# A change to a kernel

A Trainium2 kernel in raw Bass. Each change is traced through the code before it is run; then its result is given, and at the end why.

## The inputs

From the reference program:

~~~python
kernel_name = 'mk_xattn_seq_d2_seqx_r4_78b9ad'
~~~

The reference program's inputs, by name, type and shape:

~~~text
x: float32 [16, 128, 512]
ctx_2048: float32 [16, 128, 512]
L0_xattn_ln1_w: float32 [512]
L0_xattn_ln1_b: float32 [512]
L0_xattn_ln2_w: float32 [512]
L0_xattn_ln2_b: float32 [512]
L0_xattn_maa_x: float32 [512]
L0_xattn_maa_w1: float32 [512, 160]
L0_xattn_maa_w2: float32 [5, 32, 512]
L0_xattn_maa_stack: float32 [5, 512]
L0_xattn_time_decay: float32 [512]
L0_xattn_decay_w1: float32 [512, 64]
L0_xattn_decay_w2: float32 [64, 512]
L0_xattn_faaaa: float32 [32, 16]
L0_xattn_Wr: float32 [512, 512]
L0_xattn_Wk: float32 [512, 512]
L0_xattn_Wv: float32 [512, 512]
L0_xattn_Wg: float32 [512, 512]
L0_xattn_Wo: float32 [512, 512]
L0_xattn_gn_w: float32 [512]
L0_xattn_gn_b: float32 [512]
L0_xattn_ffn_maa_k: float32 [512]
L0_xattn_ffn_maa_r: float32 [512]
L0_xattn_ffn_Wk: float32 [512, 512]
L0_xattn_ffn_Wr: float32 [512, 512]
L0_xattn_ffn_Wv: float32 [512, 512]
L1_xattn_ln1_scale: float32 [512]
L1_xattn_ln1_offset: float32 [512]
L1_xattn_wq1: float32 [512, 2048]
L1_xattn_bq1: float32 [2048]
L1_xattn_wk1: float32 [512, 2048]
L1_xattn_bk1: float32 [2048]
L1_xattn_wv1: float32 [512, 2048]
L1_xattn_bv1: float32 [2048]
L1_xattn_wo1: float32 [2048, 512]
L1_xattn_bo1: float32 [512]
L1_xattn_bias_k1: float32 [1, 1, 16, 128]
L1_xattn_bias_v1: float32 [1, 1, 16, 128]
L1_xattn_ln2_scale: float32 [512]
L1_xattn_ln2_offset: float32 [512]
L1_xattn_wq2: float32 [512, 2048]
L1_xattn_bq2: float32 [2048]
L1_xattn_wk2: float32 [512, 2048]
L1_xattn_bk2: float32 [2048]
L1_xattn_wv2: float32 [512, 2048]
L1_xattn_bv2: float32 [2048]
L1_xattn_wo2: float32 [2048, 512]
L1_xattn_bo2: float32 [512]
L1_xattn_bias_k2: float32 [1, 1, 16, 128]
L1_xattn_bias_v2: float32 [1, 1, 16, 128]
L1_xattn_ln_mlp_scale: float32 [512]
L1_xattn_ln_mlp_offset: float32 [512]
L1_xattn_w_fc1: float32 [512, 2048]
L1_xattn_b_fc1: float32 [2048]
L1_xattn_w_fc2: float32 [2048, 512]
L1_xattn_b_fc2: float32 [512]
~~~

## The kernel

This version passes the check below. Parts that the changes do not touch are left out, as marked.

~~~python
import math
from contextlib import ExitStack
import numpy as np
import concourse.bass as bass
from concourse import mybir
ALU = mybir.AluOpType
ACT = mybir.ActivationFunctionType
AX = mybir.AxisListType.X
F32 = mybir.dt.float32
FR = mybir.dt.float32r
P = 128
B, L, E = 16, 128, 512
EC = E // P
NQ = B // 4
QT = 4 * L
HS = 16
EPS = 1e-5
NH, KD = 16, 128
# ... lines 19 to 26 left out
class Steps:
    def __init__(self, engine, sem, base=0):
        self.engine, self.sem, self.base, self.n = engine, sem, base, 0
    def link(self, instruction):
        self.n += 1
        instruction.then_inc(self.sem, 1)
        self.engine.wait_ge(self.sem, self.base + self.n)
def mm3(pe, out, lhs, rhs, first, last):
    pe.matmul(out, lhs[0], rhs[0], start=first, stop=False)
    pe.matmul(out, lhs[0], rhs[1], start=False, stop=False)
    return pe.matmul(out, lhs[1], rhs[0], start=False, stop=last)
# ... lines 38 to 52 left out
def time_mix(nc, io, x2, common):
    MIX = [None, 1, 2, 0, 3, 4]
    STEPS = 32
    with ExitStack() as ctx:
# ... lines 57 to 68 left out
        wv, wk, wr = [raw[:, j * EC:(j + 1) * EC, :] for j in range(3)]
# ... lines 70 to 156 left out
        def _(sp):
# ... lines 158 to 163 left out
            sp.dma_start(wv[:], io["l0w"][0]).then_inc(wv_in, 16)
# ... lines 165 to 196 left out
            for w, (full, count) in enumerate(((v_full, NQ * 4), (k_full, NQ * 4), (r_full, NQ * 4))):
                sp.wait_ge(full, count)
                sp.dma_start((wv, wk, wr)[w], io["l0w"][5 + w]).then_inc(cm_first_in, 16)
# ... lines 200 to 274 left out
        def _(act):
# ... lines 276 to 278 left out
            def norm_apply(q, b):
                if b == 0:
                    act.wait_ge(ln_step, q * 6 + 6)
                act.activation(xa[:, b, :], xq[:, b, :], ACT.Identity, bias=shiftb[:, b:b + 1],
                               scale=rstd[:, b:b + 1]).then_inc(xn0_ready, 1)
# ... lines 284 to 288 left out
            def attended(q, f):
                act.wait_ge(rs_used, q * STEPS + 8 * (f + 1))
                if f < 3:
                    act.wait_ge(bonus_full, q * 4 + (f + 2))
                act.activation(h5[:], mx[f % 2][:], ACT.Copy).then_inc(att_ready, 1)
# ... lines 294 to 319 left out
            def body(q, first, last=False):
# ... lines 321 to 377 left out
                for t in range(STEPS):
# ... lines 379 to 383 left out
                    for f in range(EC):
# ... lines 385 to 395 left out
                        if t == 8 * f + 10:
                            attended(q, f)
# ... lines 398 to 401 left out
                        if not last and t == (20, 22, 24, 28)[f]:
                            norm_apply(q + 1, f)
                    if not last and t == 15:
                        roots(q + 1)
            def joint(q):
# ... lines 407 to 410 left out
                attended(q, 3)
# ... lines 412 to 414 left out
            def closing(q):
                attended(q, 3)
# ... lines 417 to 420 left out
            for b in range(4):
                norm_apply(0, b)
# ... lines 423 to 428 left out
            with act.Fori(1, NQ - 1) as q:
# ... lines 430 to 434 left out
        def _(v):
            def norm_stats(q, b):
                if b == 0:
                    v.wait_ge(x_in[0], q * 48 + 48)
                elif b == 3:
                    v.wait_ge(x_in[1], q * 16 + 16)
                v.bn_stats(stats[:, b, :], xq[:, b, :]).then_inc(ln_step, 1)
# ... lines 442 to 503 left out
            def body(q, first, last=False):
                for c in range(EC):
                    mix(q, 4, c, first)
                    if first:
                        norm_stats(q + 1, c)
# ... lines 509 to 513 left out
                for t in range(STEPS):
# ... lines 515 to 532 left out
                    if not last and t == 17:
                        norm_scale(q + 1)
                    if not last and t == 18:
                        norm_shift(q + 1)
            def joint(q):
                more = q + 2 < NQ
                if more:
                    norm_stats(q + 2, 0)
                    norm_stats(q + 2, 1)
# ... lines 542 to 545 left out
                if more:
                    norm_stats(q + 2, 2)
                    norm_stats(q + 2, 3)
# ... lines 549 to 566 left out
            for b in range(4):
                norm_stats(0, b)
# ... lines 569 to 593 left out
        def _(pe):
# ... lines 595 to 661 left out
            def body(q, first):
# ... lines 663 to 673 left out
                def spread(t):
# ... lines 675 to 691 left out
                    else:
                        for part in (v_hi, v_lo):
                            for e in range(2):
                                k = 32 * (2 * (t % 2) + e)
                                ins = pe.matmul(vb[:, 2 * (t % 2) + e, :], spread_r[k:k + 32, u, :], part[k:k + 32, g % 2, :],
                                                start=part is v_hi, stop=part is v_lo)
# ... lines 698 to 703 left out
                def value(f, chunks):
# ... lines 705 to 714 left out
                    project(wv, xv, f, chunks, v_full)
# ... lines 716 to 889 left out
            with pe.Fori(1, NQ - 1) as q:
# ... lines 891 to 894 left out
def channel_mix(nc, io, x2, x3, common, early):
    with ExitStack() as ctx:
# ... lines 897 to 924 left out
        x_in, res_in, added = sem("x_in"), sem("res_in"), sem("added")
# ... lines 926 to 934 left out
        def _(sp):
            sp.wait_ge(x2_out, NQ * 16 + 16)
            def load_and_store(q, more):
# ... lines 938 to 942 left out
                if not more:
# ... lines 944 to 946 left out
                    sp.dma_start(early["sv"][:], io["wv"][0]).then_inc(early["wv_in"], 16)
                    sp.dma_start(early["hv"][:], io["head_vec"]).then_inc(early["const_in"], 16)
                    sp.dma_start(early["bvr"][:], io["bvb"][0]).then_inc(early["dv_in"], 16)
                sp.wait_ge(added, q * 4 + 4)
                sp.dma_start(x3[bass.ds(q * 4, 4)].rearrange("b t e -> t b e"), xres[:]).then_inc(x3_out, 16)
            with sp.Fori(0, NQ - 1) as q:
# ... lines 953 to 958 left out
        def _(act):
# ... lines 960 to 994 left out
            with act.Fori(0, NQ - 1) as q:
# ... lines 996 to 1004 left out
        def _(v):
# ... lines 1006 to 1059 left out
            def add(q):
                v.wait_ge(res_in, q * 16 + 16)
                for b in range(4):
# ... lines 1063 to 1066 left out
                    v.tensor_tensor(xres[:, b, :], xres[:, b, :], gy[:, b, :], ALU.add).then_inc(added, 1)
# ... lines 1068 to 1074 left out
            with v.Fori(0, NQ - 1) as q:
# ... lines 1076 to 1086 left out
        def _(pe):
# ... lines 1088 to 1093 left out
            def keys(q, read=None):
                for f in range(EC):
                    if read is not None:
# ... lines 1097 to 1109 left out
            def values(q):
# ... lines 1111 to 1126 left out
            with pe.Fori(0, NQ - 1) as q:
# ... lines 1128 to 1132 left out
                values(q)
                keys(q + 1, q * 4)
            receptances(NQ - 1)
            values(NQ - 1)
def cross_attend(nc, io, x3, out, common, early):
    HT = 8
    G = NH // 2
# ... lines 1140 to 1146 left out
    with ExitStack() as ctx:
# ... lines 1148 to 1154 left out
        hv, sk, sv, bvr = early["hv"], early["sk"], early["sv"], early["bvr"]
# ... lines 1156 to 1167 left out
        wq, wk, wv = two("wq", [P, EC, 256]), two("wk", [P, EC, 256]), two("wv", [P, EC, 256])
# ... lines 1169 to 1176 left out
        cT = [two("ct%d" % i, [P, QT]) for i in range(2)]
# ... lines 1178 to 1182 left out
        dv = sb("dv", [P, 256])
        ps = ctx.enter_context(nc.psum_tensor("ca_ps", [P, 8, QT], F32))
        const_in, dv_in, wk_in, wv_in, c_in = [early[n] for n in ("const_in", "dv_in", "wk_in", "wv_in", "c_in")]
        x3_out = common["x3_out"]
        bo_in, dv_ready = sem("bo_in"), sem("dv_ready")
        x_in = [sem("x_in%d" % quad) for quad in range(2)]
        out_done = sem("out_done")
        c_hi, c_split = sem("c_hi"), sem("c_split")
        wq_in, wo_in = sem("wq_in"), sem("wo_in")
        wq_hi, wk_hi, wv_hi, wo_hi = sem("wq_hi"), sem("wk_hi"), sem("wv_hi"), sem("wo_hi")
        wq_split, wk_split, wv_split, wo_split = sem("wq_split"), sem("wk_split"), sem("wv_split"), sem("wo_split")
        bn_done, stats_ready, std_ready, xn0_ready = sem("bn_done"), sem("stats_ready"), sem("std_ready"), sem("xn0_ready")
        rstd_done, lnT_full, lh_dve, lh_act, h_hi, h_split = (sem("rstd_done"), sem("lnT_full"), sem("lh_dve"), sem("lh_act"),
                                                              sem("h_hi"), sem("h_split"))
        bo_added = sem("bo_added")
        q_full, k_full, v_full, o_full = sem("q_full"), sem("k_full"), sem("v_full"), sem("o_full")
        q_out, k_out, v_out, o_out, kcol = sem("q_out"), sem("k_out"), sem("v_out"), sem("o_out"), sem("kcol")
        sc_full, mx_done, max_done, exp_done = sem("sc_full"), sem("mx_done"), sem("max_done"), sem("exp_done")
        rs_done, norm_done = sem("rs_done"), sem("norm_done")
        blocks_ready, pv_full, ct_hi, ct_split = sem("blocks_ready"), sem("pv_full"), sem("ct_hi"), sem("ct_split")
        blocks_out = [sem("blocks_out%d" % hd) for hd in range(2)]
        pt_in = [sem("pt_in%d" % hd) for hd in range(2)]
        act_waited = sem("act_waited")
        fc1_full, gelu_ready, u_hi, u_split = sem("fc1_full"), sem("gelu_ready"), sem("u_hi"), sem("u_split")
        class Unit:
            def __init__(self, h, st, g, quad):
                self.h, self.st, self.g, self.quad = h, st, g, quad
                self.n = g * 2 + ((h * 2 + st) * 16 + quad)
                self.wq = g + (h * 24 + st * 8)
# ... lines 1212 to 1217 stand in the diff
                self.m = g * 2 + (h * 16 + quad)
                self.wq = g + (h * 24 + 16)
                self.o = g * 2 + (h * 48 + 32 + quad)
                self.ln = (h * 3 + 2) * 2 + quad
# ... lines 1222 to 1230 stand in the diff
                slot(MlpUnit(h, g, 0), MlpUnit(h, g, 1), None)
            slot(MlpUnit(h, G - 2, 1), MlpUnit(h, G - 1, 0), None)
            slot(MlpUnit(h, G - 1, 0), MlpUnit(h, G - 1, 1), Unit(1, 0, 0, 0) if h == 0 else None)
        def whole(engine, first, second, slot, turn, mlp_turn, mlp_second, mlp_slot, mlp_last):
            first()
            for h in range(2):
                second(Unit(h, 0, 0, 0), Unit(h, 0, 0, 1))
                units(engine, h, 0, slot)
                turn(Unit(h, 0, G - 1, 1), Unit(h, 1, 0, 0))
                second(Unit(h, 1, 0, 0), Unit(h, 1, 0, 1))
                units(engine, h, 1, slot)
                mlp_turn(Unit(h, 1, G - 1, 1), Unit(1, 0, 0, 0) if h == 0 else None, MlpUnit(h, 0, 0))
                mlp_second(MlpUnit(h, 0, 0), MlpUnit(h, 0, 1))
                mlp_units(engine, h, mlp_slot)
                mlp_last(MlpUnit(h, G - 1, 1), Unit(1, 0, 0, 0) if h == 0 else None)
        def wait_apart(act):
            act.sem_inc(act_waited, 1)
        def head_col(U, kind, hd):
            return hv[:, bass.ds(U.g * 2 + ((U.st * 5 + HV[kind]) * NH + hd), 1)]
        block = ctx.enter_context(nc.Block())
        @block.sync
        def _(sp):
            def ctx_in(h, quad):
                t0 = h * HT * L + quad * QT
                sp.dma_start(xres[1][:, quad * 4:quad * 4 + 4, :], io["ctxT"][:, :, t0:t0 + QT]).then_inc(c_in[quad], 16)
            def res_in(h, quad):
                b = h * HT + quad * 4
                sp.dma_start(xres[h][:, quad * 4:quad * 4 + 4, :], x3[b:b + 4].rearrange("b t e -> t b e")).then_inc(x_in[quad], 16)
            def res_out(h, quad):
                b = h * HT + quad * 4
                sp.wait_ge(o_out, 4 * (h * 48 + 46 + quad) + 4)
# ... lines 1262 to 1271 left out
            def probs(h, i, quad):
                for hd in range(2):
                    probs_across(Unit(h, i // 8, i % 8, quad), hd)
            res_in(0, 0)
            sp.wait_ge(x3_out, NQ * 16 + 16)
            sp.dma_start(sq[:], io["wq"][0]).then_inc(wq_in, 16)
# ... lines 1278 to 1280 left out
            for h in range(2):
                for i in range(16):
# ... lines 1283 to 1290 left out
                    if more:
                        sp.wait_ge(wv_split, kv + 1)
                        sp.dma_start(sv[:], io["wv"][(kv + 1) % 16]).then_inc(wv_in, 16)
# ... lines 1294 to 1296 left out
                    sp.dma_start(sq[:], io["wq"][i + 1]).then_inc(wq_in, 16)
# ... lines 1298 to 1306 left out
                for i in range(16, 24):
# ... lines 1308 to 1312 left out
                    sp.dma_start(sq[:], io["wq"][(i + 1) % 24]).then_inc(wq_in, 16)
# ... lines 1314 to 1320 left out
        def _(gp):
# ... lines 1322 to 1326 left out
            def add_bo(h, st, quad):
                gp.wait_ge(xn0_ready, ((h * 3 + st) * 2 + quad) * 4 + 4)
                for b in range(quad * 4, quad * 4 + 4):
                    ins = gp.tensor_tensor(xres[h][:, b, :], xres[h][:, b, :], bo[:, st, :], ALU.add)
# ... lines 1331 to 1345 left out
        def _(act):
            def split_q(i, k):
                act.wait_ge(wq_in, (i + 1) * 16)
                act.activation(wq[0][:, :, k * P:(k + 1) * P], sq[:, :, k * P:(k + 1) * P], ACT.Copy).then_inc(wq_hi, 1)
            def split_one(w, raw, w_in, w_hi, i):
                act.wait_ge(w_in, (i + 1) * 16)
                act.activation(w[0][:], raw[:], ACT.Copy).then_inc(w_hi, 1)
# ... lines 1353 to 1361 left out
            def exps(A, hd):
                act.wait_ge(max_done, A.n * 2 + (hd + 1))
                for b in range(4):
                    o = (b % 2) * KW
                    ins = act.activation(pr[hd][:, b, :], ps[:, BANK_SC + b // 2, o:o + KW], ACT.Exp,
                                         bias=nbs[hd][:, b:b + 1], scale=SCALE, accum_out=sms[hd][:, b:b + 1])
                ins.then_inc(exp_done, 1)
            def context_hi(A, hd):
                act.wait_ge(pv_full, A.n * 2 + (hd + 1))
                wait_apart(act)
                act.activation(cT[hd][0][:], ps[:, CTX_BANKS[hd], :], ACT.Identity, bias=head_col(A, "bias_v", hd)).then_inc(ct_hi, 1)
# ... lines 1373 to 1375 left out
            def norm_hi(ln, st, quad):
                act.wait_ge(lnT_full, ln + 1)
                for c in (2, 3):
                    w, b_ = VEC["s%d" % (st + 1)] + c, VEC["o%d" % (st + 1)] + c
# ... lines 1380 to 1391 left out
            def first():
                C = Unit(0, 0, 0, 0)
                split_one(wk, sk, wk_in, wk_hi, 0)
# ... lines 1395 to 1397 left out
                split_one(wv, sv, wv_in, wv_hi, 0)
# ... lines 1399 to 1406 left out
                query_out(C, 0, BANK_Q)
                query_out(C, 1, BANK_K)
            def second(A, C):
                exps(A, 0)
                key_out(C, 0)
                split_one(wo, so, wo_in, wo_hi, C.wq)
                exps(A, 1)
                key_out(C, 1)
                roots(C.ln)
                split_one(wk, sk, wk_in, wk_hi, C.wkv + 1)
                context_hi(A, 0)
                context_hi(A, 1)
                norm_hi(C.ln, C.st, 1)
                query_out(C, 0, BANK_Q)
                split_q(C.wq + 1, 0)
                query_out(C, 1, BANK_K)
                split_q(C.wq + 1, 1)
            def slot(A, C):
                exps(A, 0)
                query_out(C, 0, BANK_Q)
                if C.quad == 0:
                    split_one(wv, sv, wv_in, wv_hi, C.wkv)
                else:
                    split_one(wo, so, wo_in, wo_hi, C.wq)
                key_out(C, 0)
                exps(A, 1)
                query_out(C, 1, BANK_Q)
                if C.quad == 1:
                    split_q(C.wq + 1, 0)
# ... lines 1436 to 1445 stand in the diff
                split_one(wv, sv, wv_in, wv_hi, C.wkv)
                exps(A, 1)
                key_out(C, 1)
                roots(C.ln)
                context_hi(A, 0)
                context_hi(A, 1)
                norm_hi(C.ln, C.st, 0)
                query_out(C, 0, BANK_Q)
                query_out(C, 1, BANK_K)
# ... lines 1455 to 1466 stand in the diff
                context_hi(A, 1)
                norm_hi(M.ln, 2, 0)
            def gelus(M, k):
                act.wait_ge(fc1_full, M.m * 2 + (k + 1))
                if not (isinstance(M.g, int) and M.m == 0 and k == 0):
                    act.wait_ge(u_split, M.m * 2 + (k - 1))
                wait_apart(act)
                act.activation(gelu[:, k, :], ps[:, M.banks[k], :], ACT.Gelu,
                               bias=hv[:, bass.ds(M.g * 2 + (10 * NH + k), 1)]).then_inc(gelu_ready, 1)
                act.wait_ge(gelu_ready, M.m * 2 + (k + 1))
                act.activation(M.u[k][0][:], gelu[:, k, :], ACT.Copy).then_inc(u_hi, 1)
            def mlp_second(B, M):
                act.wait_ge(o_full, B.o * 4)
                split_one(wo, so, wo_in, wo_hi, M.wq)
                roots(M.ln)
                gelus(B, 0)
                gelus(B, 1)
                norm_hi(M.ln, 2, 1)
                gelus(M, 0)
                split_q(M.wq + 1, 0)
                gelus(M, 1)
                split_q(M.wq + 1, 1)
                if M.h == 0:
                    ctx_hi(3)
            def mlp_slot(B, M, C):
                if C is not None:
                    roots(C.ln)
                if M.quad == 1:
                    act.wait_ge(o_full, B.o * 4)
                    split_one(wo, so, wo_in, wo_hi, M.wq)
                for k in range(2):
                    gelus(M, k)
                    if M.quad == 1:
                        split_q(M.wq + 1, k)
            def mlp_last(B, C):
                if C is not None:
# ... lines 1503 to 1505 left out
            whole(act, first, second, slot, turn, mlp_turn, mlp_second, mlp_slot, mlp_last)
        @block.vector
        def _(v):
            def split_q(i, k):
                v.wait_ge(wq_hi, i * 2 + (k + 1))
                v.tensor_tensor(wq[1][:, :, k * P:(k + 1) * P], sq[:, :, k * P:(k + 1) * P], wq[0][:, :, k * P:(k + 1) * P],
                                ALU.subtract).then_inc(wq_split, 1)
            def split_one(w, raw, w_hi, w_split, i):
                v.wait_ge(w_hi, i + 1)
                v.tensor_tensor(w[1][:], raw[:], w[0][:], ALU.subtract).then_inc(w_split, 1)
            def value_out(C, i):
                v.wait_ge(v_full, C.n * 2 + (i + 1))
                v.wait_ge(dv_ready, C.wkv + 1)
                v.tensor_tensor(vT[C.quad][:, 2 * i:2 * i + 2, :], ps[:, BANK_O + i, :].rearrange("p (b m) -> p b m", b=2),
                                dv[:].rearrange("p (a m) -> p a m", a=1).broadcast_to([P, 2, 256]), ALU.subtract).then_inc(v_out, 1)
            def key_col(C, hd):
                v.wait_ge(k_full, C.n * 2 + (hd + 1))
                col = (C.st * 5 + HV["bias_k"]) * NH + hd
                v.tensor_scalar(kT[hd][:, :, L:KW], hv[:, bass.ds(C.g * 2 + col, 1)].rearrange("p (a b) -> p a b", b=1).broadcast_to([P, 4, 1]),
                                1.0, None, ALU.mult).then_inc(kcol, 1)
            def row_max(A, hd):
                v.wait_ge(sc_full, A.n * 2 + (hd + 1))
                sc = ps[:, BANK_SC:BANK_SC + 2, 0:2 * KW].rearrange("p a (b k) -> p a b k", b=2)
                v.tensor_reduce(mxs[hd][:].rearrange("p (a b) -> p a b", a=2), sc, AX, ALU.max).then_inc(mx_done, 1)
                v.wait_ge(mx_done, A.n * 2 + (hd + 1))
                v.tensor_scalar(nbs[hd][:], mxs[hd][:], -SCALE, None, ALU.mult).then_inc(max_done, 1)
            def normalise(A, hd):
                v.wait_ge(exp_done, A.n * 2 + (hd + 1))
                v.reciprocal(rss[hd][:], sms[hd][:]).then_inc(rs_done, 1)
                v.wait_ge(rs_done, A.n * 2 + (hd + 1))
                v.tensor_tensor(pr[hd][:, :, 0:L], pr[hd][:, :, 0:L],
                                rss[hd][:].rearrange("p (a b) -> p a b", b=1).broadcast_to([P, 4, L]), ALU.mult).then_inc(norm_done, 1)
                v.wait_ge(norm_done, A.n * 2 + (hd + 1))
                v.wait_ge(blocks_out[hd], A.n * 16)
                v.transpose(pb[hd][:].rearrange("p j b s -> p b j s"), pr[hd][:, :, 0:L].rearrange("p b (j s) -> p b j s", s=TB)).then_inc(blocks_ready, 1)
            def context_lo(A, hd):
                v.wait_ge(ct_hi, A.n * 2 + (hd + 1))
                v.scalar_tensor_tensor(out=cT[hd][1][:], in0=ps[:, CTX_BANKS[hd], :], scalar=head_col(A, "bias_v", hd),
                                       in1=cT[hd][0][:], op0=ALU.add, op1=ALU.subtract).then_inc(ct_split, 1)
            def add_output(U, b):
                v.wait_ge(bo_added, U.ln + 1)
                v.wait_ge(o_full, U.o * 4 + (b + 1))
                v.tensor_tensor(xres[U.h][:, U.quad * 4 + b, :], xres[U.h][:, U.quad * 4 + b, :], ps[:, BANK_O + b % 2, :],
                                ALU.add).then_inc(o_out, 1)
            def batch_stats(h, quad, batches):
                for b in batches:
                    v.bn_stats(stats[:, b, :], xres[h][:, quad * 4 + b, :]).then_inc(bn_done, 1)
            def joined_stats(ln):
                v.wait_ge(bn_done, ln * 4 + 4)
                v.memset(rstd[:, :], 1.0)
                for b in range(4):
                    ins = v.bn_aggr(mv[:, b, :], stats[:, b, :])
                ins.then_inc(stats_ready, 1)
            def norm_stats(ln, h, quad):
                batch_stats(h, quad, range(4))
                joined_stats(ln)
            def norm_apply(ln, h, quad):
                v.wait_ge(std_ready, ln + 1)
                v.reciprocal(rstd[:, :], std[:, :]).then_inc(rstd_done, 1)
                v.wait_ge(rstd_done, ln + 1)
                if ln > 0:
                    v.wait_ge(h_split, ln * 4)
# ... lines 1568 to 1580 stand in the diff
                                    ALU.subtract).then_inc(h_split, 1)
            def ctx_lo(n):
                v.wait_ge(c_hi, n + 4)
                quad = n % 2
                v.tensor_tensor(c2[1][:, :, quad * QT:(quad + 1) * QT], xres[1][:, quad * 4:quad * 4 + 4, :],
                                c2[0][:, :, quad * QT:(quad + 1) * QT], ALU.subtract).then_inc(c_split, 1)
            def first():
                C = Unit(0, 0, 0, 0)
                split_one(wk, sk, wk_hi, wk_split, 0)
                for c in range(EC):
                    v.wait_ge(c_hi, c + 1)
                    v.tensor_tensor(c2[1][:, c, 0:QT], xres[1][:, c, :], c2[0][:, c, 0:QT], ALU.subtract).then_inc(c_split, 1)
                split_one(wv, sv, wv_hi, wv_split, 0)
                v.wait_ge(x_in[0], 16)
                norm_stats(0, 0, 0)
                v.wait_ge(const_in, 16)
                key_col(C, 0)
                norm_apply(0, 0, 0)
                key_col(C, 1)
                split_q(0, 0)
                split_q(0, 1)
                ctx_lo(1)
                value_out(C, 0)
                value_out(C, 1)
                norm_lo(0, 0, 0, None)
                v.wait_ge(x_in[1], 16)
            def second(A, C):
                row_max(A, 0)
                if C.h == 1 and C.st == 0:
                    v.wait_ge(x_in[1], 32)
                if C.st == 1:
                    v.wait_ge(o_out, A.o * 4)
                batch_stats(C.h, 1, (0, 1))
                normalise(A, 0)
                row_max(A, 1)
                batch_stats(C.h, 1, (2, 3))
                normalise(A, 1)
                joined_stats(C.ln)
                split_one(wo, so, wo_hi, wo_split, C.wq)
                norm_apply(C.ln, C.h, 1)
                value_out(C, 0)
                split_one(wk, sk, wk_hi, wk_split, C.wkv + 1)
                value_out(C, 1)
                context_lo(A, 0)
                context_lo(A, 1)
                norm_lo(C.ln, C.st, 1, A)
                split_q(C.wq + 1, 0)
                split_q(C.wq + 1, 1)
            def slot(A, C):
                row_max(A, 0)
                normalise(A, 0)
                row_max(A, 1)
                if C.quad == 0:
                    key_col(C, 0)
                    split_one(wv, sv, wv_hi, wv_split, C.wkv)
                else:
                    split_one(wo, so, wo_hi, wo_split, C.wq)
                normalise(A, 1)
                if C.quad == 1:
                    split_q(C.wq + 1, 0)
                else:
# ... lines 1642 to 1647 stand in the diff
                    split_one(wk, sk, wk_hi, wk_split, C.wkv + 1)
                context_lo(A, 1)
# ... lines 1650 to 1655 stand in the diff
                batch_stats(C.h, 0, (0, 1))
                normalise(A, 0)
                row_max(A, 1)
                split_one(wv, sv, wv_hi, wv_split, C.wkv)
                normalise(A, 1)
                batch_stats(C.h, 0, (2, 3))
                joined_stats(C.ln)
                key_col(C, 0)
                key_col(C, 1)
                norm_apply(C.ln, C.h, 0)
                value_out(C, 0)
                value_out(C, 1)
                context_lo(A, 0)
                context_lo(A, 1)
                norm_lo(C.ln, C.st, 0, A)
            def gelu_lo(M, k):
# ... lines 1672 to 1697 stand in the diff
            def mlp_second(B, M):
                v.wait_ge(o_out, B.o * 4)
                norm_stats(M.ln, M.h, 1)
                split_one(wo, so, wo_hi, wo_split, M.wq)
                norm_apply(M.ln, M.h, 1)
                gelu_lo(B, 0)
                gelu_lo(B, 1)
                norm_lo(M.ln, 2, 1, B)
                gelu_lo(M, 0)
                split_q(M.wq + 1, 0)
                gelu_lo(M, 1)
                split_q(M.wq + 1, 1)
                if M.h == 0:
                    ctx_lo(3)
            def mlp_slot(B, M, C):
                if C is not None:
                    v.wait_ge(x_in[0], 32)
                    norm_stats(C.ln, C.h, 0)
                if M.quad == 1:
                    split_one(wo, so, wo_hi, wo_split, M.wq)
                gelu_lo(M, 0)
                if M.quad == 1:
                    split_q(M.wq + 1, 0)
                add_output(B, 0)
                gelu_lo(M, 1)
                if M.quad == 1:
                    split_q(M.wq + 1, 1)
                for b in range(1, 4):
                    add_output(B, b)
                if C is not None:
                    norm_apply(C.ln, C.h, 0)
            def mlp_last(B, C):
                if C is not None:
                    norm_lo(C.ln, 0, 0, B)
                else:
                    for b in range(4):
                        add_output(B, b)
            v.memset(std[:], 1.0)
            whole(v, first, second, slot, turn, mlp_turn, mlp_second, mlp_slot, mlp_last)
        @block.tensor
        def _(pe):
            def query(C, hd, bank):
                pe.wait_ge(q_out, C.n * 2 + (hd if bank == BANK_Q else 0))
                pe.wait_ge(wq_split, C.wq * 2 + (hd + 1))
                for c in range(EC):
                    if isinstance(C.g, int) and C.g == 0:
                        pe.wait_ge(h_split, C.ln * 4 + (c + 1))
                    ins = mm3(pe, ps[:, bank, :], [t[:, c, hd * P:(hd + 1) * P] for t in wq],
                              [t[:, c, C.quad * QT:(C.quad + 1) * QT] for t in h2], c == 0, c == EC - 1)
                ins.then_inc(q_full, 1)
            def key(C, hd, chunks=range(EC)):
                if 0 in chunks:
                    pe.wait_ge(k_out, C.n * 2 + hd)
                    pe.wait_ge(wk_split, C.wkv + 1)
# ... lines 1752 to 1754 left out
                if EC - 1 in chunks:
                    ins.then_inc(k_full, 1)
            def value(C, i, outs, parts=(0, 1)):
                if 0 in parts:
                    pe.wait_ge(o_out, outs)
                    pe.wait_ge(wv_split, C.wkv + 1)
                for b in parts:
                    t0 = C.quad * QT + (i * 2 + b) * L
                    for c in range(EC):
                        ins = mm3(pe, ps[:, BANK_O + i, b * 256:(b + 1) * 256], [t[:, c, t0:t0 + L] for t in c2],
                                  [t[:, c, :] for t in wv], c == 0, c == EC - 1)
                if 1 in parts:
                    ins.then_inc(v_full, 1)
            def scores(A, hd):
                pe.wait_ge(q_out, A.n * 2 + (hd + 1))
                pe.wait_ge(k_out, A.n * 2 + (hd + 1))
                pe.wait_ge(kcol, A.wkv * 2 + (hd + 1))
                pe.wait_ge(exp_done, A.n * 2 + hd)
                for b in range(4):
                    o = (b % 2) * KW
                    ins = pe.matmul(ps[:, BANK_SC + b // 2, o:o + KW], qT[hd][:, b * L:(b + 1) * L], kT[hd][:, b, :],
                                    start=True, stop=True)
                ins.then_inc(sc_full, 1)
            def context(A, hd):
                pe.wait_ge(pt_in[hd], A.n * 16 + 16)
                pe.wait_ge(v_out, A.n * 2 + 2)
                if not (isinstance(A.g, int) and A.n == 0):
                    pe.wait_ge(ct_split, A.n * 2 + (hd - 1))
                for b in range(4):
# ... lines 1784 to 1792 stand in the diff
                        pe.wait_ge(o_out, U.o * 4 + (b - 1))
                    for k in range(2):
                        if values is not None and b == 0:
                            pe.wait_ge(ct_split, U.n * 2 + (k + 1))
# ... lines 1797 to 1804 stand in the diff
                for b in range(4):
                    pe.wait_ge(xn0_ready, ln * 4 + (b + 1))
                    for c in range(EC):
                        ins = pe.transpose(ps[:, LN_BANKS[c], b * P:(b + 1) * P], lt[:, b, c * P:(c + 1) * P], ident[:])
                ins.then_inc(lnT_full, 1)
            def first():
                C = Unit(0, 0, 0, 0)
                for c in range(EC):
                    pe.wait_ge(c_split, c + 1)
                    key(C, 0, (c,))
                key(C, 1)
                value(C, 0, 0)
                value(C, 1, 0)
                pe.wait_ge(const_in, 16)
                norm_transpose(0, 0, 2)
                query(C, 0, BANK_Q)
                query(C, 1, BANK_K)
                pe.wait_ge(c_split, 5)
            def passing(A, C):
                scores(A, 0)
                pe.wait_ge(q_out, C.n * 2)
                key(C, 0)
                scores(A, 1)
                key(C, 1)
                value(C, 0, A.o * 4 - 1 if C.n > 1 else 0)
                value(C, 1, A.o * 4 if C.n > 1 else 0)
                context(A, 0)
                context(A, 1)
                pe.wait_ge(exp_done, A.n * 2 + 2)
                norm_transpose(C.ln, C.n * 2, C.n * 2 + 2)
                attended(A, C.n * 2 + 2)
                query(C, 0, BANK_Q)
                query(C, 1, BANK_K)
            def second(A, C):
                if C.h == 1 and C.st == 0:
                    pe.wait_ge(c_split, 7)
                passing(A, C)
            def slot(A, C):
                scores(A, 0)
                query(C, 0, BANK_Q)
                key(C, 0)
                scores(A, 1)
# ... lines 1847 to 1855 stand in the diff
                passing(A, C)
            def hidden(M, k):
                pe.wait_ge(wq_split, M.wq * 2 + (k + 1))
                for c in range(EC):
                    if isinstance(M.g, int) and M.g == 0:
                        pe.wait_ge(h_split, M.ln * 4 + (c + 1))
                    ins = mm3(pe, ps[:, M.banks[k], :], [t[:, c, k * P:(k + 1) * P] for t in wq],
                              [t[:, c, M.quad * QT:(M.quad + 1) * QT] for t in h2], c == 0, c == EC - 1)
                ins.then_inc(fc1_full, 1)
            def mlp_out(B):
# ... lines 1866 to 1891 stand in the diff
                norm_transpose(M.ln, M.h * 64 + 64, M.h * 62 + 66)
                mlp_out(B)
                hidden(M, 0)
                hidden(M, 1)
            def mlp_slot(B, M, C):
                for k in range(2):
                    pe.wait_ge(gelu_ready, M.m * 2 + (k - 3))
                    hidden(M, k)
                mlp_out(B)
            def mlp_last(B, C):
                if C is not None:
                    pe.wait_ge(gelu_ready, B.m * 2 + 2)
                    norm_transpose(C.ln, C.n * 2, C.n * 2 + 2)
                mlp_out(B)
                if C is not None:
                    query(C, 0, BANK_Q)
                    query(C, 1, BANK_K)
            whole(pe, first, second, slot, turn, mlp_turn, mlp_second, mlp_slot, mlp_last)
def build(nc, io, out):
    x2 = nc.dram_tensor("x2_dram", (B, L, E), F32, kind="Internal").ap()
    x3 = nc.dram_tensor("x3_dram", (B, L, E), F32, kind="Internal").ap()
    with ExitStack() as whole:
        def sb(n, s, d=F32):
            return whole.enter_context(nc.sbuf_tensor(n, s, d))
        def sem(n):
            return whole.enter_context(nc.semaphore(n))
        common = {"vec": sb("vec", [P, NV]), "ident": sb("ident", [P, P]), "eps": sb("eps", [P, 1]),
                  "prev0": sb("prev0", [P, EC, B]), "xq": sb("xq", [P, 4, E]), "xres": sb("xres", [P, 4, E]),
                  "raw": sb("raw", [P, 3 * EC, E]), "cm_first_in": sem("cm_first_in"),
                  "x2_out": sem("x2_out"), "x3_out": sem("x3_out")}
        time_mix(nc, io, x2, common)
        early = {"hv": sb("ca_hv", [P, 11 * NH]), "ctx": sb("ca_xres1", [P, 8, E]), "sk": sb("ca_sk", [P, EC, 256]),
                 "sv": sb("ca_sv", [P, EC, 256]), "bvr": sb("ca_bvr", [P, 2, 256]),
# ... lines 1925 to 1933 left out
def layouts(i):
# ... lines 1935 to 1967 left out
    a["l0w"] = np.stack([w_tiles(w, E)[0] for w in l0w.values()])
# ... lines 1969 to 1978 left out
    a["wq"] = np.concatenate(q + [q[0][0:1]])
    a["wk"] = np.concatenate([w_tiles(i[p + n], 256) for n in ("wk1", "wk2")])
    a["wv"] = np.concatenate([w_tiles(i[p + n], 256) for n in ("wv1", "wv2")])
# ... lines 1982 to 1995 left out
~~~

## The check

Each version is built for the chip and then run in the instruction-level simulator with its race detector on. The run must end, and the outputs must be finite and agree with the reference within bounds. A version can fail by a data race, a semaphore race, a deadlock, NaN or inf, wrong values, a read of memory that it has not written, or a refusal by the build. The simulator fills memory that was never written with NaN and refuses most reads of bytes that still belong to an earlier tile.

## Change 1, to the kernel above

~~~diff
--- before.py
+++ after.py
@@ -1212,6 +1212,7 @@
                 self.wkv = g + (h * 16 + st * 8)
                 self.o = g * 2 + (h * 48 + st * 16 + quad)
                 self.ln = (h * 3 + st) * 2 + quad
+                self.last = isinstance(g, int) and (h, st, g, quad) == (1, 1, G - 1, 1)
         class MlpUnit:
             def __init__(self, h, g, quad):
                 self.h, self.g, self.quad = h, g, quad
@@ -1222,9 +1223,13 @@
                 self.banks = FC_BANKS[quad]
                 self.u = cT if quad else uT
         def units(engine, h, st, slot):
-            with engine.Fori(1, G) as g:
+            peeled = int((h, st) == (1, 1))
+            with engine.Fori(1, G - peeled) as g:
                 slot(Unit(h, st, g - 1, 1), Unit(h, st, g, 0))
                 slot(Unit(h, st, g, 0), Unit(h, st, g, 1))
+            if peeled:
+                slot(Unit(h, st, G - 2, 1), Unit(h, st, G - 1, 0))
+                slot(Unit(h, st, G - 1, 0), Unit(h, st, G - 1, 1))
         def mlp_units(engine, h, slot):
             with engine.Fori(1, G - 1) as g:
                 slot(MlpUnit(h, g - 1, 1), MlpUnit(h, g, 0), None)
@@ -1436,10 +1441,14 @@
                 key_out(C, 1)
                 if C.quad == 1:
                     split_q(C.wq + 1, 1)
+                if C.last:
+                    exps(C, 0)
                 context_hi(A, 0)
-                if C.quad == 1:
+                if C.quad == 1 and not C.last:
                     split_one(wk, sk, wk_in, wk_hi, C.wkv + 1)
                 context_hi(A, 1)
+                if C.last:
+                    exps(C, 1)
             def turn(A, C):
                 exps(A, 0)
                 key_out(C, 0)
@@ -1455,12 +1464,10 @@
             def mlp_turn(A, C, M):
                 if C is not None:
                     ctx_hi(2)
-                exps(A, 0)
-                if C is not None:
+                    exps(A, 0)
                     key_out(C, 0)
                     split_one(wv, sv, wv_in, wv_hi, C.wkv)
-                exps(A, 1)
-                if C is not None:
+                    exps(A, 1)
                     key_out(C, 1)
                 roots(M.ln)
                 context_hi(A, 0)
@@ -1568,13 +1575,13 @@
                 for b in range(4):
                     v.tensor_scalar(lt[:, b, :], xres[h][:, quad * 4 + b, :], mv[:, b, 0:1], rstd[:, b:b + 1], ALU.subtract,
                                     ALU.mult).then_inc(xn0_ready, 1)
-            def norm_lo(ln, st, quad, U):
+            def norm_lo(ln, st, quad, U, added=0):
                 v.wait_ge(lnT_full, ln + 1)
                 for c in (0, 1):
                     w, b_ = VEC["s%d" % (st + 1)] + c, VEC["o%d" % (st + 1)] + c
                     v.tensor_scalar(lt[:, c, :], ps[:, LN_BANKS[c], :], vec[:, w:w + 1], vec[:, b_:b_ + 1], ALU.mult, ALU.add).then_inc(lh_dve, 1)
                 for c in range(EC):
-                    if U is not None:
+                    if U is not None and c >= added:
                         add_output(U, c)
                     v.wait_ge(h_hi, ln * 4 + (c + 1))
                     v.tensor_tensor(h2[1][:, c, quad * QT:(quad + 1) * QT], lt[:, c, :], h2[0][:, c, quad * QT:(quad + 1) * QT],
@@ -1642,6 +1649,9 @@
                     key_col(C, 1)
                 if C.quad == 1:
                     split_q(C.wq + 1, 1)
+                if C.last:
+                    last_unit(A, C)
+                    return
                 context_lo(A, 0)
                 value_out(C, 0)
                 if C.quad == 1:
@@ -1650,6 +1660,21 @@
                 value_out(C, 1)
                 for b in range(4):
                     add_output(A, b)
+            def last_unit(A, C):
+                value_out(C, 0)
+                row_max(C, 0)
+                normalise(C, 0)
+                context_lo(A, 0)
+                context_lo(A, 1)
+                row_max(C, 1)
+                value_out(C, 1)
+                add_output(A, 0)
+                normalise(C, 1)
+                add_output(A, 1)
+                v.wait_ge(o_out, A.o * 4 + 2)
+                batch_stats(A.h, 0, (0, 1))
+                add_output(A, 2)
+                add_output(A, 3)
             def turn(A, C):
                 row_max(A, 0)
                 v.wait_ge(o_out, A.o * 4)
@@ -1672,26 +1697,30 @@
                 v.wait_ge(u_hi, M.m * 2 + (k + 1))
                 v.tensor_tensor(M.u[k][1][:], gelu[:, k, :], M.u[k][0][:], ALU.subtract).then_inc(u_split, 1)
             def mlp_turn(A, C, M):
+                if C is None:
+                    v.wait_ge(o_out, A.o * 4)
+                    batch_stats(M.h, 0, (2, 3))
+                    joined_stats(M.ln)
+                    norm_apply(M.ln, M.h, 0)
+                    context_lo(A, 0)
+                    context_lo(A, 1)
+                    add_output(A, 0)
+                    add_output(A, 1)
+                    norm_lo(M.ln, 2, 0, A, 2)
+                    return
                 row_max(A, 0)
-                if C is not None:
-                    ctx_lo(2)
+                ctx_lo(2)
                 v.wait_ge(o_out, A.o * 4)
-                if C is None:
-                    norm_stats(M.ln, M.h, 0)
                 normalise(A, 0)
                 row_max(A, 1)
-                if C is not None:
-                    split_one(wv, sv, wv_hi, wv_split, C.wkv)
+                split_one(wv, sv, wv_hi, wv_split, C.wkv)
                 normalise(A, 1)
-                if C is not None:
-                    norm_stats(M.ln, M.h, 0)
-                if C is not None:
-                    key_col(C, 0)
-                    key_col(C, 1)
+                norm_stats(M.ln, M.h, 0)
+                key_col(C, 0)
+                key_col(C, 1)
                 norm_apply(M.ln, M.h, 0)
-                if C is not None:
-                    value_out(C, 0)
-                    value_out(C, 1)
+                value_out(C, 0)
+                value_out(C, 1)
                 context_lo(A, 0)
                 context_lo(A, 1)
                 norm_lo(M.ln, 2, 0, A)
@@ -1784,9 +1813,9 @@
                     ins = pe.matmul(ps[:, CTX_BANKS[hd], b * L:(b + 1) * L], vT[A.quad][:, b, hd * P:(hd + 1) * P],
                                     pT[hd].rearrange("p (i b s) -> p b i s", i=4, b=4)[:, b], start=True, stop=True)
                 ins.then_inc(pv_full, 1)
-            def outputs(U, lhs, w, values=None):
+            def outputs(U, lhs, w, values=None, batches=range(4)):
                 pe.wait_ge(wo_split, w + 1)
-                for b in range(4):
+                for b in batches:
                     if values is not None and b < 2:
                         pe.wait_ge(v_out, values + (b - 1))
                     if b > 0 or not (isinstance(U.g, int) and U.o == 0):
@@ -1797,8 +1826,8 @@
                         ins = mm3(pe, ps[:, BANK_O + b % 2, :], [t[:, b * L:(b + 1) * L] for t in lhs[k]],
                                   [t[:, k, :] for t in wo], k == 0, k == 1)
                     ins.then_inc(o_full, 1)
-            def attended(A, values):
-                outputs(A, cT, A.wq, values)
+            def attended(A, values, batches=range(4)):
+                outputs(A, cT, A.wq, values, batches)
             def norm_transpose(ln, queries, keys):
                 pe.wait_ge(q_out, queries)
                 pe.wait_ge(k_out, keys)
@@ -1847,9 +1876,13 @@
                 query(C, 1, BANK_Q)
                 key(C, 1)
                 value(C, 0, A.o * 4 - 1)
+                if C.last:
+                    scores(C, 0)
                 context(A, 0)
                 value(C, 1, A.o * 4, (0,))
                 context(A, 1)
+                if C.last:
+                    scores(C, 1)
                 value(C, 1, A.o * 4, (1,))
                 attended(A, C.n * 2 + 2)
             def turn(A, C):
@@ -1866,26 +1899,26 @@
                 pe.wait_ge(u_split, B.m * 2 + 2)
                 outputs(B, B.u, B.wq)
             def mlp_turn(A, C, M):
-                scores(A, 0)
                 if C is not None:
+                    scores(A, 0)
                     pe.wait_ge(c_split, 6)
                     key(C, 0)
-                scores(A, 1)
-                if C is not None:
+                    scores(A, 1)
                     key(C, 1)
-                if C is not None:
                     value(C, 0, A.o * 4 - 1)
                     value(C, 1, A.o * 4)
                     context(A, 0)
                     context(A, 1)
                     pe.wait_ge(exp_done, A.n * 2 + 2)
                     norm_transpose(M.ln, A.n * 2 + 2, A.n * 2 + 4)
+                    attended(A, A.n * 2 + 4)
                 else:
-                    pe.wait_ge(exp_done, A.n * 2 + 2)
                     context(A, 0)
                     context(A, 1)
+                    attended(A, A.n * 2 + 2, (0, 1))
+                    pe.wait_ge(exp_done, A.n * 2 + 2)
                     norm_transpose(M.ln, A.n * 2 + 2, A.n * 2 + 2)
-                attended(A, A.n * 2 + (2 if C is None else 4))
+                    attended(A, A.n * 2 + 2, (2, 3))
                 hidden(M, 0)
                 hidden(M, 1)
             def mlp_second(B, M):
~~~

### Trace

1. Diff inventory.
   - Unit gains `self.last`, true only for (h, st, g, quad) = (1,1,7,1).
   - `units` peels g=7 for (1,1).
   - Scalar slot: `exps(C, 0)` and `exps(C, 1)` are added and the `wk` split is dropped for last (pr, sms, exp_done, wk_hi).
   - Scalar `mlp_turn`: exps only when C exists.
   - `norm_lo` gains `added`.
   - Vector: `last_unit` is new, and `mlp_turn` gets a separate C None path (stats, xres, o_out, bn_done, max_done, v_out, ct_split).
   - Tensor: `outputs` and `attended` take `batches`; scores(C,·) are added in slot; `mlp_turn` is split (BANK_SC, BANK_O, CTX_BANKS, LN_BANKS).

2. Loop peel. With G=8, Fori(1,7) covers g=1..6, then slots (6,1)->(7,0) and (7,0)->(7,1) follow. Coverage equals Fori(1,8). Does an integer g wake an `isinstance` guard? Those need g==0, n==0 or o==0; here n=61 to 63 and o=77 to 79. None fires. `bass.ds` with an integer g is already used through `second`. In the loop g is no int, so `last` is False there.

3. Numbers for the last slot, A=(1,1,7,0), C=(1,1,7,1): A.n=62, C.n=63, A.o=78, C.o=79, C.wkv=31, C.wq=39, C.ln=9. M.ln=10, M.wq=40.

4. Dropped `wk` split, index 32. Who waits for it? `key` waits `wk_split, C.wkv + 1`, at most 32, met by splits 0..31. Both act and vector drop it: vector returns before its `if C.quad == 1` branch. The sync lines that load `sk` are left out. A refill keyed like the printed `sv` one (`wv_split, kv + 1`) needs 32, which exists.

5. Tensor `scores(C, 0)` waits for q_out 127, k_out 127, kcol 63, exp_done 126. On act, `query_out(C,0)`, `key_out(C,0)`, `exps(A,1)` precede. kcol 63 and 64 come from `key_col(C, ·)` in the quad 0 slot, same wkv. exp_done 126 means both reads of BANK_SC for A ended, and `row_max(A,1)` precedes the second through max_done. The bank is free. `scores(C, 1)` waits for exp_done 127, after exps(C,0), so the second overwrite is ordered too.

6. Does a cycle appear? Vector: `value_out(C,0)` needs v_full 127, which value(C,0) gives ahead of scores(C,0). `row_max(C,0)` needs sc_full 127 and gives max_done 127. Act exps(C,0) gives exp_done 127, and normalise(C,0) proceeds. Act `context_hi(A,0)` needs pv_full 125 from context(A,0), which needs pt_in[0] 1008, v_out 126 and ct_split 123, all from before. `context(A,1)` needs ct_split 124, also earlier. Vector context_lo gives 125 and 126. Tensor scores(C,1) gives sc_full 128, row_max(C,1) max_done 128, and exps(C,1) runs after both context_hi. value(C,1,(1,)) gives v_full 128 and value_out v_out 128. attended(A) b=0 needs v_out 127, ct_split 125/126 and o_out 311. add_output(A,0) runs, then normalise(C,1) needs exp_done 128, reachable. attended b=2 waits for o_out 313 and b=3 for 314, matching the adds in order. No cycle.

7. Softmax buffers. exps(C,0) writes pr[0] while the transpose of A head 0 could read it? It waits for max_done 127, incremented by a vector instruction after normalise(A,0) and (A,1) on a strict FIFO engine. nbs[0] is rewritten only after sc_full 127, past exp_done 126. pb[0] is rewritten after `v.wait_ge(blocks_out[hd], A.n * 16)` = 1008, when A's block has left.

8. pT[0]. Formerly scores(C,0) followed context(A,0) on the tensor queue, so C's blocks could not exist before A's context was complete. Now scores(C,0) comes first, and normalise(C,0) can signal blocks_ready 127 while context(A,0) still reads pT[0]. A wait on pv_full 125 in `probs_across` would order the incoming DMA. That body is in lines 1262 to 1271, left out. The same question stands for pT[1]: scores(C,1) follows context(A,1) in tensor order, and matmuls complete in order as the Trainium skill's TensorE page states, so head 1 is ordered anyway. Head 0 stays open on the printed text.

9. BANK_O. value(C,0) needs o_out 311, value(C,1) 312; the previous unit's adds ended at 312. The two halves of BANK_O+1 are split by context(A,1) and scores(C,1), other banks. The b=1 start flag clears the bank's written bits, but the b=0 group is already complete, and the PSUM page says data is kept.

10. Early statistics. add_output(A,0) and (A,1) reach o_out 314; `v.wait_ge(o_out, A.o * 4 + 2)` is 314, then bn_stats reads xres[1] rows 0,1. In mlp_turn o_out 316 covers rows 2,3. bn_done starts at 40, becomes 44, and joined_stats waits for 44. The stats rows were last read for ln 9, whose aggregation preceded std_ready 10, waited for by vector. Closed.

11. mlp_turn, now A=(1,1,7,1). Vector norm_apply needs std_ready 11 from act roots, after exps(C,1), reachable. h_split 40 holds. Tensor contexts need pt_in 1024, v_out 128 and ct_split 125/126. act context_hi gives ct_hi 127/128 and context_lo ct_split 127/128. attended (0,1): o_out 315 and 316, present. norm_transpose needs exp_done 128, q_out 128, k_out 128, xn0_ready 41..44. attended (2,3): o_out 317, 318 from add_output 0 and 1, issued before norm_lo. norm_lo with added=2 adds batches 2,3 at c=2,3; o_full 319 and 320 follow norm_transpose. hidden waits for h_split 41..44, and the tensor queue has already passed attended. mlp_second's o_out 320 is met. No cycle.

12. LN_BANKS against the first two outputs: the bank tuple is left out. Formerly norm_transpose ran with no ct_split or o_out wait before attended, directly after contexts in CTX_BANKS, and in the C case after values in BANK_O whose v_out was awaited only later. A bank shared with either would have lost data, so they are disjoint. The new order adds no shared bank.

13. xres writers. gpsimd `add_bo` for ln 10 waits for xn0_ready 44, after every vector read of rows 0..3; add_output(A) touches rows 4..7 and waits for bo_added 10. Disjoint.

14. Weights and operands. wo index 39 is used by both attended calls; mlp_second splits the next after `o_full` 320. split_q(40) keeps its place. No new operand kind appears.

15. Weighing. All printed counts agree and no cycle is found. The riskiest new access is the DMA for the last unit's head 0 into pT[0] beside context(A,0), whose closing wait lies in an unseen line. The riskiest printed one, scores(C,0) over BANK_SC, is closed by `pe.wait_ge(exp_done, A.n * 2 + hd)`. The forecast is a pass, with a data race as the alternative.

Verdict before the run: it passes the check (chance of passing: 71 in 100).

### Result

The version passed the check. It also gave the right result on a Trainium2 chip.

## Why change 1 passed

A near version deadlocked:

~~~text
DeadlockException: Deadlock detected!
simulate(): machine quiescent with 20 timeline(s) still parked — deadlock:
  core 0 I-10130: parked on SemWait { wait: SyncWait { sync_type: semaphore, id: 216, ant_name: Some("ca_bn_done"), wait_mode: sem_ge_imm, wait_value: Some(44), wait_reg: None }, receive_overhead_ns: 7 }
  core 0 I-14126: parked on SemWait { wait: SyncWait { sync_type: semaphore, id: 248, ant_name: Some("ca_pt_in0"), wait_mode: sem_ge_imm, wait_value: Some(1024), wait_reg: None }, receive_overhead_ns: 12 }
[cut]
~~~

From that version to this one:

~~~diff
--- before.py
+++ after.py
@@ -1224,7 +1224,11 @@
                 self.u = cT if quad else uT
         def units(engine, h, st, slot):
-            with engine.Fori(1, G) as g:
+            peeled = int((h, st) == (1, 1))
+            with engine.Fori(1, G - peeled) as g:
                 slot(Unit(h, st, g - 1, 1), Unit(h, st, g, 0))
                 slot(Unit(h, st, g, 0), Unit(h, st, g, 1))
+            if peeled:
+                slot(Unit(h, st, G - 2, 1), Unit(h, st, G - 1, 0))
+                slot(Unit(h, st, G - 1, 0), Unit(h, st, G - 1, 1))
         def mlp_units(engine, h, slot):
             with engine.Fori(1, G - 1) as g:
~~~

The easiest break is a last unit whose work is dropped from `mlp_turn` without being done in `slot`. `C.last` guards the moved work, and its definition needs `isinstance(g, int)`. Inside `engine.Fori`, g is a loop value rather than a Python int, so `last` is False there. The peeled call `slot(Unit(h, st, G - 1, 0), Unit(h, st, G - 1, 1))` has g = 7 and makes it True.

The near version kept `with engine.Fori(1, G) as g:`. Its n = 63 unit took the ordinary branch: no `scores(C, ·)`, `exps(C, ·)` or `last_unit`. The new `mlp_turn` with C None no longer supplies them either.

`batch_stats(A.h, 0, (0, 1))` was therefore missing. bn_done was 40 after ln 9, rows 2 and 3 raised it to 42, and `joined_stats` waited for 10*4+4 = 44, the first message line. No `normalise` made head 0's blocks for n = 63, so `context` waited on `pt_in[0]` for 63*16+16 = 1024, the second line. The pairing of instruction ids with these calls follows from names and values. The deciding rule comes from the code: in these `engine.Fori` loops, where g is a loop value, work keyed on a Python int needs a trip unrolled in Python.

The trace in hindsight. Step 2 decided it: it gives the peeled g values and says `last` is False in the loop. Steps 10 and 11 recount the two waits that the near version starved: bn_done 40 to 44, and pt_in 63*16+16 = 1024. Step 2 did not follow what an unpeeled loop would starve.

Step 4 leans on unseen `sk` loads and step 12 on an unseen bank tuple, argued from earlier order. Step 8's doubt, pT[0] refilled during `context(A, 0)`, rests on the left-out body of `probs_across`. The race detector reported nothing there, so the run settles it for the simulator; the right chip result agrees but proves no ordering.

To carry over. When work moves from a later phase into a loop's last trip behind a flag tested with `isinstance(g, int)`, check that this trip is unrolled in Python on every engine, and count the semaphores the later phase still waits for.
